# A change to a kernel

A Trainium2 kernel in raw Bass. Each change is traced through the code before it is run; then its result is given, and at the end why.

## The inputs

The reference program's inputs, by name, type and shape:

~~~text
x: float32 [2, 256, 256]
ctx_1024: float32 [2, 4096, 256]
mask_BxS2_bk0: bool [2, 4096]
mask_BxS2_ik0: int32 [2, 4096]
L0_xattn_Wq: float32 [256, 256]
L0_xattn_bq: float32 [256]
L0_xattn_Wk: float32 [256, 256]
L0_xattn_bk: float32 [256]
L0_xattn_Wv: float32 [256, 256]
L0_xattn_bv: float32 [256]
L0_xattn_Wo: float32 [256, 256]
L0_xattn_bo: float32 [256]
L0_attn_scale1: float32 [256]
L0_attn_scale2: float32 [256]
L0_attn_gamma: float32 [256]
L0_attn_qkv_w: float32 [768, 256]
L0_attn_proj_w: float32 [256, 256]
L0_attn_proj_b: float32 [256]
L0_attn_conv1_w: float32 [512, 256]
L0_attn_conv1_b: float32 [512]
L0_attn_conv2_w: float32 [256, 512]
L0_attn_conv2_b: float32 [256]
L0_ffn_w1_w: float32 [1024, 256]
L0_ffn_w1_s: float32 [1024]
L0_ffn_w2_w: float32 [1024, 256]
L0_ffn_w2_s: float32 [1024]
L0_ffn_h1_w: float32 [1024, 1024]
L0_ffn_h1_s: float32 [1024]
L0_ffn_h2_w: float32 [1024, 1024]
L0_ffn_h2_s: float32 [1024]
L0_ffn_w3_w: float32 [256, 1024]
L0_ffn_w3_s: float32 [256]
L1_xattn_Wq: float32 [256, 256]
L1_xattn_bq: float32 [256]
L1_xattn_Wk: float32 [256, 256]
L1_xattn_bk: float32 [256]
L1_xattn_Wv: float32 [256, 256]
L1_xattn_bv: float32 [256]
L1_attn_Wq: float32 [256, 256]
L1_attn_Wk: float32 [256, 256]
L1_attn_Wv: float32 [256, 256]
L1_attn_gamma: float32 [1]
L1_ffn_gate_w: float32 [8, 256]
L1_ffn_w_gate: float32 [8, 128, 256]
L1_ffn_w_up: float32 [8, 128, 256]
L1_ffn_w_down: float32 [8, 256, 128]
L2_xattn_Wq: float32 [256, 256]
L2_xattn_bq: float32 [256]
L2_xattn_Wk: float32 [256, 256]
L2_xattn_bk: float32 [256]
L2_xattn_Wv: float32 [256, 256]
L2_xattn_bv: float32 [256]
L2_attn_W_k: float32 [256, 256]
L2_attn_W_v: float32 [256, 256]
L2_attn_W_o: float32 [256, 256]
L2_ffn_router_w: float32 [256, 8]
L2_ffn_router_b: float32 [8]
L2_ffn_routed_w1: float32 [8, 256, 128]
L2_ffn_routed_w3: float32 [8, 256, 128]
L2_ffn_routed_w2: float32 [8, 128, 256]
L2_ffn_shared_w1: float32 [2, 256, 128]
L2_ffn_shared_w3: float32 [2, 256, 128]
L2_ffn_shared_w2: float32 [2, 128, 256]
L3_xattn_q_w: float32 [256, 256]
L3_xattn_q_b: float32 [256]
L3_xattn_k_w: float32 [256, 256]
L3_xattn_k_b: float32 [256]
L3_xattn_v_w: float32 [256, 256]
L3_xattn_v_b: float32 [256]
L3_attn_Wq: float32 [256, 256]
L3_attn_Wk: float32 [256, 256]
L3_attn_Wv: float32 [512, 256]
L3_attn_Wg: float32 [512, 256]
L3_attn_Wo: float32 [256, 512]
L3_attn_gnorm_w: float32 [128]
L3_ffn_wq: float32 [256, 256]
L3_ffn_bq: float32 [256]
L3_ffn_wk: float32 [256, 256]
L3_ffn_bk: float32 [256]
L3_ffn_wv: float32 [256, 256]
L3_ffn_bv: float32 [256]
L3_ffn_wo: float32 [256, 256]
L3_ffn_bo: float32 [256]
L3_ffn_ln1_g: float32 [256]
L3_ffn_ln1_b: float32 [256]
L3_ffn_ln2_g: float32 [256]
L3_ffn_ln2_b: float32 [256]
L3_ffn_wr: float32 [256, 8]
L3_ffn_w1: float32 [8, 256, 1024]
L3_ffn_b1: float32 [8, 1024]
L3_ffn_w2: float32 [8, 1024, 256]
L3_ffn_b2: float32 [8, 256]
~~~

## The kernel

This version passes the check below. Parts that the changes do not touch are left out, as marked.

~~~python
import itertools
from contextlib import ExitStack
import numpy as np
import concourse.bass as bass
from concourse import mybir
ALU = mybir.AluOpType
ACT = mybir.ActivationFunctionType
F32 = mybir.dt.float32
BF16 = mybir.dt.bfloat16
U8 = mybir.dt.uint8
I32 = mybir.dt.int32
AX = mybir.AxisListType.X
T = 512
KEYS = 4096
BIG = float(2 ** 30)
MINUS2 = float(np.array([0xBF80BF80], np.uint32).view(np.float32)[0])
PACK = {
    "c": [("ident", 128), ("triu", 128), ("iota8", 32), ("ones", 128)],
    "s0": [("Wq", 512), ("Wk", 512), ("Wv", 512), ("Wo", 512), ("bq", 2), ("bk", 2), ("bv", 2), ("bo", 256)],
    "s1": [("qkv", 1536), ("proj", 512), ("conv1", 1024), ("conv2", 1024), ("s1", 2), ("s2", 2),
           ("gamma", 256), ("pb", 256), ("c1b", 4), ("c2b", 256), ("bd16", 128)],
    "s2": [("w1", 2048), ("w2", 2048), ("w3", 2048), ("w1s", 8), ("w2s", 8), ("h1s", 8), ("h2s", 8), ("w3s", 256)],
    "s2h": [(f"h{i}", 1024) for i in range(16)],
# ... lines 24 to 27 left out
    "s7": [("Wkp", 1024), ("Wk", 512), ("Wvp", 1024), ("Wo", 1024), ("bd32", 128), ("nsel", 128),
           ("dsel", 128), ("rows", 4)],
# ... lines 30 to 34 left out
    "s11": [("Wq", 1024), ("Wk", 1024), ("Wv", 512), ("Wo", 1024), ("bq", 4), ("bk", 4), ("bv", 256), ("bo", 256),
            ("g1", 2), ("b1n", 2), ("g2", 2), ("b2n", 2), ("wr", 16), ("b1", 64), ("b2", 256), ("dsel", 128),
# ... lines 37 to 39 left out
def places():
    at, where, span = 0, {}, {}
    for stage, entries in PACK.items():
        start = at
        for name, cols in entries:
            where[stage, name] = (at - start, cols)
            at += cols
        span[stage] = (start, at - start)
    return where, span, at
WHERE, SPAN, TOTAL = places()
class Silent:
    def then_inc(self, *a):
        return self
    def op(self, *a, **k):
        return self
    wait_ge = dma_start = matmul = transpose = activation = copy = mul = op
    tensor_scalar = tensor_tensor = tensor_copy = tensor_reduce = reciprocal = op
    memset = bn_stats = bn_aggr = scalar_tensor_tensor = op
class Program:
    def __init__(self, name, e, semaphore, at):
        self.name, self.e, self.semaphore, self.at = name, e, semaphore, at
        self.count, self.seen, self.latest = {}, {}, None
    def inc(self, what, *point, by=1):
        what = f"{self.name}_{what}"
        self.count[what] = self.count.get(what, 0) + by
# ... lines 65 to 70 stand in the diff
        self.at["end", self.name, stage] = self.latest
    def wait_ge(self, *points):
        need = {}
        for p in points:
            if p is None:
                continue
            what, value = self.at.get(p, (None, 0))
            assert what or type(self.e) is Silent, p
            if value > max(self.seen.get(what, 0), need.get(what, 0)):
                need[what] = value
        for what, value in need.items():
            self.seen[what] = value
            self.e.wait_ge(self.semaphore(what), value)
    def wait_last(self):
        what, value = self.latest
# ... lines 86 to 88 left out
class Banks:
    def __init__(self, has):
        self.has, self.busy, self.rings = has, {}, []
    def ring(self, *slots):
        self.rings.append(Ring(self, slots))
        return self.rings[-1]
# ... lines 95 to 100 left out
class Ring:
    def __init__(self, banks, slots):
        self.banks, self.slots, self.i = banks, slots, 0
    def take(self, use, *gone):
        slot = self.slots[self.i % len(self.slots)]
        self.i += 1
        before = [p for b in slot for p in self.banks.busy.get(b, ())]
        for b in slot:
            self.banks.busy[b] = gone
        assert self.banks.has.setdefault(use, slot) == slot, use
        return slot[0], before
def mm(te, o, pairs, first=True, final=True):
    n = len(pairs)
    for k, (l, r) in enumerate(pairs):
        last = te.matmul(o, l, r, start=first and k == 0, stop=final and k == n - 1, skip_group_check=True)
    return last
def mat(a, kt):
    return a.rearrange("p (k o) -> p k o", k=kt)
def tok(i):
    return slice(i * 128, i * 128 + 128)
def up8(a):
    return a.unsqueeze(2).to_broadcast([128, 4, 8])
def perceiver(nc, pack, x_in, ctx_n, ctx_t, mask0, mask1, rows9, out):
    with ExitStack() as ctx:
        def sb(name, shape, dt=F32):
            return ctx.enter_context(nc.sbuf_tensor(name, shape, dt))
        PS = ctx.enter_context(nc.psum_tensor("PS", [128, 8, 512], F32))
# ... lines 128 to 130 left out
        H = sb("H", [128, 4, 256])
        HT = sb("HT", [128, 2, 512])
        CST = sb("CST", [128, SPAN["c"][1]])
        SM = sb("SM", [128, 1200])
        AR = sb("AR", [128, 15640])
        CNf = CN[:].rearrange("p a b -> p (a b)")
        CTf = CT[:].rearrange("p a b -> p (a b)")
        Hf = H[:].rearrange("p a b -> p (a b)")
        named, at, has = {}, {}, {}
# ... lines 140 to 143 left out
        def view(base, off, *shape):
            n = int(np.prod(shape))
            a = base[:, off:off + n]
            if len(shape) == 2:
                a = a.rearrange("p (a b) -> p a b", b=shape[1])
            if len(shape) == 3:
                a = a.rearrange("p (a b c) -> p a b c", b=shape[1], c=shape[2])
            if len(shape) == 4:
                a = a.rearrange("p (a b c d) -> p a b c d", b=shape[1], c=shape[2], d=shape[3])
            return a
# ... lines 154 to 156 left out
        def sm(*shape):
            n = int(np.prod(shape))
            a = view(SM, sm_at[0], *shape)
            sm_at[0] += n
            assert sm_at[0] < 1150
            return a
        def placed(stage, base, off, first=None, end=None):
            names = [name for name, _ in PACK[stage]]
            a = names.index(first) if first else 0
            b = names.index(end) if end else len(names)
            lo = WHERE[stage, names[a]][0]
            hi = WHERE[stage, names[b]][0] if b < len(names) else SPAN[stage][1]
# ... lines 169 to 172 left out
            start = SPAN[stage][0]
            return got, (base[:, off:off + hi - lo], pack[:, start + lo:start + hi])
# ... lines 175 to 178 left out
        banks = Banks(has)
        PB = banks.ring((0,), (1,), (2,), (3,), (4,), (5,))
        def bank(*use):
            return PS[:, banks.of(*use)[0], :]
        KEEP = CST[:, 0:256].bitcast(BF16)
        def keep_pe(pe, n, *name, b=None):
# ... lines 185 to 187 left out
            for _ in range(n):
# ... lines 189 to 196 left out
        def warm(ac, func):
            ac.wait_ge(("one",), ("warmed", warmed[0] - 1) if warmed[0] else None)
            ac.e.activation(one, one, func).then_inc(*ac.inc("warm", "warmed", warmed[0]))
            warmed[0] += 1
        def end_act(ac, stage):
            warm(ac, ACT.Sqrt)
            ac.end(stage)
        def norm_dve(dv, s, src, dst, mv, rs, *points, name="h", scale=1.0, eps=1e-5):
            ve = dv.e
            dv.wait_ge(*points)
            ve.tensor_scalar(rs, mv[:, :, 1], scale, eps, ALU.mult, ALU.add).then_inc(*dv.inc("norm", name + "_var", s))
            dv.wait_ge((name + "_var", s))
            ve.reciprocal(rs, rs).then_inc(*dv.inc("norm", name + "_inv", s))
            for i in range(4):
                dv.wait_ge((name + "_rs", s))
                ve.tensor_scalar(dst[:, i, :], src[:, i, :], mv[:, i, 0:1], rs[:, i:i + 1], ALU.subtract,
                                 ALU.mult).then_inc(*dv.inc("norm", name, s, i))
        def stats_dve(dv, s, src, st, mv, i, name, *points):
            dv.wait_ge(*points)
            dv.e.bn_stats(st[:, i, :], src[:, i, :]).then_inc(*dv.inc("norm", name + "_st", s, i))
            dv.wait_ge((name + "_st", s, i))
            dv.e.bn_aggr(mv[:, i, :], st[:, i, :]).then_inc(*dv.inc("norm", name + "_mv", s, i))
        def norm_act(ac, s, rs, name="h"):
# ... lines 220 to 225 left out
        def rms_act(ac, s, name, src, junk, ss, rs, *points):
            for i in range(4):
                ac.wait_ge(*points[i])
                ac.e.activation(junk[:, i, :], src[:, i, :], ACT.Square, accum_out=ss[:, i:i + 1]).then_inc(
# ... lines 230 to 232 left out
        def rms_dve(dv, s, name, src, dst, ss, rs):
# ... lines 234 to 238 left out
            for i in range(4):
                dv.wait_ge((name + "_rs", s))
                ve.tensor_scalar(dst[:, i, :], src[:, i, :], rs[:, i:i + 1], None, ALU.mult).then_inc(
                    *dv.inc("norm", name, s, i))
        def turn_pe(pe, s, name, src, rows, gone):
            for i in range(4):
                b, before = PB.take((name, s, i), *gone(i))
                pe.wait_ge(*before, (rows, s, i), ("cst",))
                pe.e.transpose(PS[:, b, 0:128], src[:, i, 0:128], ident)
                pe.e.transpose(PS[:, b, 128:256], src[:, i, 128:256], ident).then_inc(
                    *pe.inc("turned", name + "_ps", s, i))
        def turn_out(pr, s, name, dst, which):
            for i in range(which, 4, 2):
                pr.wait_ge((name + "_ps", s, i))
                copy = pr.e.copy if which else pr.e.tensor_copy
                copy(dst[:, :, tok(i)], bank(name, s, i)[:, 0:256].rearrange("p (k t) -> p k t", k=2)).then_inc(
# ... lines 255 to 257 left out
        def add_row_pool(pl, s, row, *points):
            for i in range(4):
                pl.wait_ge(*points)
                pl.e.tensor_tensor(X[:, i, :], X[:, i, :], row, ALU.add).then_inc(*pl.inc("row", "row", s, i))
        def add_x_dve(dv, s, i, use, *points):
            dv.wait_ge(*points)
# ... lines 264 to 292 left out
        def job_halves(kind, n):
            if kind == "k":
                b2, m, c = KEY_JOBS[n]
                s0 = b2 * KEYS + c * 512
# ... lines 297 to 300 left out
        def job_half_pe(pe, ring, kind, n, half):
            cols, pairs, first, final = job_halves(kind, n)[half]
# ... lines 303 to 314 left out
        def job_act(ac, kind, n):
# ... lines 316 to 321 left out
            else:
# ... lines 323 to 325 left out
                ac.e.copy(v[:, :, :, 0:16], ps.rearrange("p (y h r) -> p y h r", y=2, r=16)).then_inc(
# ... lines 327 to 330 left out
        def job_pool(pl, kind, n):
# ... lines 332 to 338 left out
            ge.tensor_tensor(r, r, p[:, 0, :], ALU.subtract).then_inc(*pl.inc("split", "rest", 9, n))
# ... lines 340 to 342 left out
            ge.tensor_tensor(p[:, 2, :], r, p[:, 1, :], ALU.subtract).then_inc(*pl.inc("split", "p2", 9, n))
# ... lines 344 to 351 left out
        def jobs_pool(pl, place, *points):
            for kind, n in JOBS[place]:
                if kind == "k":
                    pl.wait_ge(*points)
                job_pool(pl, kind, n)
        def job_sp(sp, kind, n):
            if kind == "k":
                b2, m, c = KEY_JOBS[n]
                sp.wait_ge(("p2", 9, n))
                sp.e.dma_start(kd9[:, b2, m * 128:m * 128 + 128, c * 512:c * 512 + 512].rearrange("s p t -> p s t"),
                               KP9[n % 2]).then_inc(*sp.lands(f"k_out{n % 2}", "stored", kind, n))
# ... lines 363 to 375 left out
        def begin_act(ac, s, rs, name="h"):
# ... lines 377 to 414 left out
        def xattn(s, W, scale, places, masked):
# ... lines 416 to 421 left out
            OT, CX = HT, Hf.rearrange("p (k t) -> p k t", k=2)
# ... lines 423 to 427 left out
            def pe_part(pe):
# ... lines 429 to 471 left out
                src, Wf, ready = OT, Wv, [("ot", s, i) for i in range(4)]
                if project:
# ... lines 474 to 478 left out
                    src, Wf, ready = CX, mat(W["Wo"], 2), [("cx", s, m) for m in range(2)]
                for i in range(4):
                    b, before = PB.take(("y", s, i), ("x", s, i))
                    pe.wait_ge(*before, *ready)
                    mm(te, PS[:, b, 0:256], [(src[:, kt, tok(i)], Wf[:, kt, :]) for kt in range(2)]).then_inc(
# ... lines 484 to 554 left out
            def act_part(ac):
                ae = ac.e
# ... lines 557 to 564 left out
                for m in range(2):
                    ac.wait_ge(("q2_ps", s, m), ("qt", s, 0), ("qt", s, 1))
                    ae.copy(QN[:, m, :], bank("q2", s, m)).then_inc(*ac.inc("proj", "qn", s, m))
                for what, i, c in xattn_steps():
# ... lines 569 to 572 left out
                    if what == "exps":
                        o = S[i % 2][:, c * 1024:c * 1024 + 1024]
                        ac.wait_ge(("nb", s, i))
                        ae.activation(o, o, ACT.Exp, bias=nb[:, i:i + 1], accum_out=rs[:, i, c:c + 1]).then_inc(
                            *ac.inc("exp", "e", s, i, c))
                    if what == "turn" and c % 2 == 1:
                        ac.wait_ge(("pt_ps", s, i, c), mix_before(i, c), ("q2_ps", s, 1))
                        ae.copy(PT[(i * 8 + c) % 4], bank("pt", s, i, c)).then_inc(*ac.inc("turn", "pt", s, i, c))
# ... lines 581 to 599 left out
        def sync_0(sp):
            se = sp.e
            se.dma_start(*cst_load).then_inc(*sp.lands("cst", "cst"))
            se.dma_start(X[:], x_in.rearrange("b (i p) d -> p (b i) d", p=128)).then_inc(*sp.lands("x_in", "x_in"))
            se.dma_start(*w0_load).then_inc(*sp.lands("w0", "w", 0))
            for b in range(2):
                se.dma_start(MW[b], mask0[b:b + 1, :].partition_broadcast(128)).then_inc(*sp.lands(f"mu{b}", "mu", b))
                for q in range(4 * b, 4 * b + 4):
                    se.dma_start(CT[:, :, q * 1024:q * 1024 + 1024], ctx_t[:, :, q * 1024:q * 1024 + 1024]).then_inc(
# ... lines 609 to 611 left out
            se.dma_start(*w9_load).then_inc(*sp.lands("w9", "w", 9))
            se.dma_start(MI9.rearrange("p (b t) -> p b t", b=2), mask1.rearrange("b (p t) -> p b t", p=128)).then_inc(
# ... lines 614 to 616 left out
            se.dma_start(*qkv_load).then_inc(*sp.lands("w1", "w", 1))
            sp.wait_ge(("bound", 1, 7))
            se.dma_start(*s1_load).then_inc(*sp.lands("w1b", "wb", 1))
# ... lines 620 to 641 left out
        w1 = [("w", 1), ("wb", 1)]
        bm = [(b, m) for b in range(2) for m in range(2)]
        def pe_1(pe):
# ... lines 645 to 649 left out
            for m in range(2):
                b, before = PB.take(("q", 1, m), ("qsq", 1, m))
                pe.wait_ge(*before, *zt, *w1)
# ... lines 653 to 666 left out
            for b2, m in bm:
                q = QF1[:, m, b2 * 256:b2 * 256 + 256]
                b, before = PB.take(("at", 1, b2, m), ("at", 1, b2, m))
                pe.wait_ge(*before, ("km", 1, b2, m), ("ks", 1, b2, m), ("q", 1, 0), ("q", 1, 1))
# ... lines 671 to 674 left out
            for i in range(4):
# ... lines 676 to 678 left out
                pe.wait_ge(*before, ("at", 1, i // 2, 0), ("at", 1, i // 2, 1))
# ... lines 680 to 695 left out
        def dve_1(dv):
            ve = dv.e
            after(dv, 1)
            norm_dve(dv, 1, X, Z1, xmv, s1_rs[1], *x_norm(1), name="z", scale=256.0, eps=0.0)
            def scaled(name, col):
                for i in range(4):
                    for kt in range(2):
                        dv.wait_ge((name + "_ps", 1, i), *w1)
# ... lines 704 to 710 left out
            for b2, m in bm:
# ... lines 712 to 718 left out
                ve.tensor_scalar(KS1[:, b2, m, :], W1["bd16"], c, None, ALU.mult).then_inc(
                    *dv.inc("mixed", "ks", 1, b2, m))
            for b2, m in bm:
                ps, t = bank("at", 1, b2, m), tmp1[:, b2, m * 256:m * 256 + 256]
# ... lines 723 to 727 left out
                ve.tensor_tensor(OT1[:, m, b2 * 256:b2 * 256 + 256], ps[:, 0:256], t, ALU.mult).then_inc(
                    *dv.inc("mixed", "at", 1, b2, m))
# ... lines 730 to 734 left out
                ve.tensor_tensor(y, y, HB1[:, i, :], ALU.add).then_inc(*dv.inc("proj", "yh", 1, i))
# ... lines 736 to 746 left out
        def act_1(ac):
            ae = ac.e
            begin_act(ac, 1, s1_rs[1], "z")
            norm_act(ac, 1, s1_rs[0])
            warm(ac, ACT.Exp)
            jobs_act(ac, JOBS["t1"])
            for m in range(2):
                ac.wait_ge(("q_ps", 1, m))
                ae.activation(QF1[:, m, :], bank("q", 1, m), ACT.Square).then_inc(*ac.inc("square", "qsq", 1, m))
                ac.wait_ge(("qsq", 1, m))
                ae.activation(QF1[:, m, :], QF1[:, m, :], ACT.Exp, scale=-0.5).then_inc(*ac.inc("exp", "q", 1, m))
            for i in range(4):
                ac.wait_ge(("kv_ps", 1, i))
                ae.activation(KV1[:, i, 0:256], bank("kv", 1, i)[:, 0:256], ACT.Square).then_inc(
                    *ac.inc("square", "ksq", 1, i))
                ac.wait_ge(("ksq", 1, i))
                ae.activation(KV1[:, i, 0:256], KV1[:, i, 0:256], ACT.Exp, scale=-0.5).then_inc(*ac.inc("exp", "k", 1, i))
            warm(ac, ACT.Sqrt)
# ... lines 765 to 767 left out
            warm(ac, ACT.Gelu)
            jobs_act(ac, JOBS["t1b"])
            for m in range(4):
                ac.wait_ge(("hd_ps", 1, m), *[("at", 1, b2, m2) for b2, m2 in bm])
                ae.activation(HD1[:, m, :], bank("hd", 1, m), ACT.Gelu, bias=W1["c1b"][:, m:m + 1]).then_inc(
                    *ac.inc("gelu", "hd", 1, m))
            end_act(ac, 1)
        def pool_1(pl):
            ge = pl.e
            pl.wait_ge(*w1)
            ge.tensor_tensor(W1["pb"], W1["pb"], W1["gamma"], ALU.mult).then_inc(*pl.inc("row", "pbg", 1))
            ge.tensor_tensor(W1["c2b"], W1["c2b"], W1["gamma"], ALU.mult).then_inc(*pl.inc("row", "c2g", 1))
            for i in range(4):
                pl.wait_ge(("h", 1, i), ("pbg", 1))
                ge.tensor_tensor(HB1[:, i, :], H[:, i, :], W1["pb"], ALU.add).then_inc(*pl.inc("row", "hb", 1, i))
            jobs_pool(pl, "b1", *[("zt", 1, i, 1) for i in range(4)])
            jobs_pool(pl, "t1")
            for i in range(4):
                pl.wait_ge(("yh", 1, i), *[("z2", 1, j) for j in range(4)])
                ge.tensor_tensor(Y1[:, i, :], Y1[:, i, :], X[:, i, :], ALU.add).then_inc(*pl.inc("row", "xy", 1, i))
            for i in range(4):
                pl.wait_ge(("xy", 1, i), ("c2g", 1))
                ge.tensor_tensor(Y1[:, i, :], Y1[:, i, :], W1["c2b"], ALU.add).then_inc(*pl.inc("row", "xyb", 1, i))
            jobs_pool(pl, "t1b")
# ... lines 792 to 809 stand in the diff
                    *pe.inc("proj", "g_ps", 2, m))
                b, before = PB.take(("u", 2, m), ("h0", 2, m))
# ... lines 812 to 830 stand in the diff
            ve = dv.e
# ... lines 832 to 842 stand in the diff
                    *dv.inc("proj", "y", 2, i))
                dv.wait_ge(("y", 2, i))
                ve.tensor_tensor(X[:, i, :], X[:, i, :], H[:, i, :], ALU.add).then_inc(*dv.inc("x", "x", 2, i))
                x_done(dv, 2, i, ("x", 2, i))
            dv.end(2)
        def act_2(ac):
            ae = ac.e
            begin_act(ac, 2, s2_rs)
# ... lines 851 to 868 stand in the diff
            pl.end(2)
        W3, w3_load = placed("s3", AR, 4096)
        def sync_2(sp):
            se = sp.e
# ... lines 873 to 893 stand in the diff
        def sync_3(sp):
            jobs_sp(sp, "b3", "t3")
            load_context(sp, 3, 1)
            sp.wait_ge(("pt_ps", 3, 2, 7))
            sp.e.dma_start(*w4_load).then_inc(*sp.lands("w4", "w", 4))
            load_context(sp, 6, 0)
        sm_begin()
        s4_rs = sm(4)
        FT4, GT4 = view(AR, 0, 2, 512), view(AR, 1024, 2, 512)
        HV4 = view(AR, 2048, 4, 256)
        P4, PT4 = view(AR, 3072, 4, 256), view(AR, 4096, 4, 256)
        mx4, nb4, sum4, ri4 = sm(4), sm(4), sm(4), sm(4)
        fg4 = [("f", 0), ("f", 1), ("g", 0), ("g", 1)]
        def pe_4(pe):
# ... lines 908 to 911 left out
            for n, m in fg4:
                w = mat(W4["Wq" if n == "f" else "Wk"], 2)
# ... lines 914 to 917 left out
            for i in range(4):
                b, before = PB.take(("v", 4, i), ("v", 4, i))
                pe.wait_ge(*before)
                mm(te, PS[:, b, 0:256], [(HT[:, kt, tok(i)], mat(W4["Wv"], 2)[:, kt, :]) for kt in range(2)]).then_inc(
# ... lines 922 to 934 left out
        def evict_4(pr, which):
            copy = pr.e.copy if which else pr.e.tensor_copy
            for n, m in fg4[which::2]:
                pr.wait_ge((n + "_ps", 4, m))
                copy((FT4 if n == "f" else GT4)[:, m, :], bank(n, 4, m)).then_inc(*pr.inc("proj", n, 4, m))
            for i in range(which, 4, 2):
                pr.wait_ge(("v_ps", 4, i))
                copy(HV4[:, i, :], bank("v", 4, i)[:, 0:256]).then_inc(*pr.inc("proj", "v", 4, i))
        def turned_4(pr, which):
            copy = pr.e.copy if which else pr.e.tensor_copy
            for i in range(which, 4, 2):
                pr.wait_ge(("pt_ps", 4, i))
                copy(PT4[:, i, :], bank("pt", 4, i)[:, 0:256]).then_inc(*pr.inc("turn", "pt", 4, i))
# ... lines 948 to 971 left out
        def act_4(ac):
            begin_act(ac, 4, s4_rs)
            warm(ac, ACT.Exp)
# ... lines 975 to 990 left out
        def sync_4(sp):
            after(sp, 4)
            sp.e.dma_start(*w5_load).then_inc(*sp.lands("w5", "w", 5))
            jobs_sp(sp, "b4", "t4")
        def first_of_max_dve(dv, s, name, src, top, w, m, oh, *points):
            ve = dv.e
            dv.wait_ge(*points)
            ve.tensor_reduce(top, src, AX, ALU.max).then_inc(*dv.inc("route", name + "_top", s))
            dv.wait_ge((name + "_top", s))
            ve.tensor_tensor(w, src, up8(top), ALU.is_equal).then_inc(*dv.inc("route", name + "_eq", s))
# ... lines 1001 to 1013 left out
        def logits_dve(dv, s, lg, row=None):
# ... lines 1015 to 1027 left out
        def rows8_dve(dv, s, dst):
            dv.wait_ge(("rt_ps", s))
            dv.e.tensor_copy(dst, PS[0:8, banks.of("rt", s)[0], :]).then_inc(*dv.inc("route", "rt", s))
        ACC = [PS[:, 6 + i // 2, (i % 2) * 256:(i % 2) * 256 + 256] for i in range(4)]
        def experts(s, W, n, n_gated, R, RT, work, gate_first):
# ... lines 1033 to 1071 left out
            def dve_part(dv):
                ve = dv.e
                rows8_dve(dv, s, RT)
                for e in range(n):
                    g, h, rb = GB[e % 2], HB[e % 3], RB[e % 2]
                    h_free = ("down", s, e - 3) if e > 2 else None
                    if gate_first:
                        dv.wait_ge(("g_ps", s, e), ("rb", s, e), gate_gone(e - 2) if e > 1 else None)
                        ve.tensor_tensor(g, bank("g", s, e), rb, ALU.mult).then_inc(*dv.inc("expert", "g", s, e))
                        dv.wait_ge(("u_ps", s, e), h_free)
# ... lines 1082 to 1084 left out
                    else:
                        dv.wait_ge(("u_ps", s, e), ("g", s, e), h_free)
# ... lines 1087 to 1096 left out
            def act_part(ac):
                ae = ac.e
                for e in range(n):
                    g, rb = GB[e % 2], RB[e % 2]
                    if e < n_gated:
                        ac.wait_ge(("rb_ps", s, e), row_gone(e - 2) if e > 1 else None)
                        ae.copy(rb, bank("rb", s, e)).then_inc(*ac.inc("expert", "rb", s, e))
                    if gate_first:
                        ac.wait_ge(("g", s, e))
                        ae.activation(g, g, ACT.Silu).then_inc(*ac.inc("expert", "silu", s, e))
                    else:
                        ac.wait_ge(("g_ps", s, e), gate_gone(e - 2) if e > 1 else None)
                        ae.activation(g, bank("g", s, e), ACT.Silu).then_inc(*ac.inc("expert", "g", s, e))
# ... lines 1110 to 1112 left out
        lg5, top5, eq5, m5, oh5 = sm(4, 8), sm(4), sm(4, 8), sm(4), sm(4, 8)
# ... lines 1114 to 1147 left out
        def sync_5(sp):
            after(sp, 5)
            sp.e.dma_start(*w6_load).then_inc(*sp.lands("w6", "w", 6))
# ... lines 1151 to 1153 left out
        def sync_6(sp):
# ... lines 1155 to 1157 left out
            sp.e.dma_start(*w7_load).then_inc(*sp.lands("w7", "w", 7))
        ROWS = (0, 0, 0, 1, 1, 2)
        COLS = (0, 1, 2, 0, 1, 0)
        def split_r_dve(dv, key, x, r, bias, scale, *points):
            dv.wait_ge(*points)
            dv.e.tensor_scalar(r, x, bias, scale, ALU.add, ALU.mult).then_inc(*dv.inc("split", "r", *key))
        def split_p0_act(ac, key, p, r, *points):
            ac.wait_ge(("r", *key), *points)
            ac.e.copy(p, r).then_inc(*ac.inc("split", "p0", *key))
        def split_d_dve(dv, key, p, r):
            dv.wait_ge(("p0", *key))
            dv.e.tensor_tensor(r, r, p, ALU.subtract).then_inc(*dv.inc("split", "rest", *key))
        def split_p1_act(ac, key, p, r):
            ac.wait_ge(("rest", *key))
            ac.e.copy(p, r).then_inc(*ac.inc("split", "p1", *key))
        def split_p2_pool(pl, key, p, r, p1):
            pl.wait_ge(("p1", *key))
            pl.wait_last()
            pl.e.tensor_tensor(p, r, p1, ALU.subtract).then_inc(*pl.inc("split", "p2", *key))
# ... lines 1177 to 1198 left out
        def attention(s, QP, KP, VP, CTX, PT, RC, dsel, scale, ready, out, extra=(None, None), free=None):
# ... lines 1200 to 1246 left out
            def act_part(ac):
                for what, u in attention_steps():
                    b2, g, cols = of_unit(u)
                    if what == "score":
                        for y in range(2):
                            b = banks.of("st", s, u, y)[0]
                            ac.wait_ge(("st_ps", s, u), ("mix", s, u - R) if u >= R else None)
                            ac.e.activation(PT[u % R][:, 2 * y:2 * y + 2, :], PS[:, b:b + 2, :], ACT.Exp,
                                            scale=scale).then_inc(*ac.inc("exp", "e", s, u, y))
# ... lines 1256 to 1274 left out
        def values_dve(dv, s, VP, row=None):
# ... lines 1276 to 1279 left out
                    dv.e.tensor_copy(by_head(VP[:, n, :]), p).then_inc(*dv.inc("proj", "v", s, n))
# ... lines 1281 to 1378 left out
        def sync_7(sp):
            se = sp.e
# ... lines 1381 to 1455 left out
        M_ROWS = [slice(64 * e, 64 * e + 49) for e in range(2)]
        R_ROWS = [slice(64 * e, 64 * e + 50) for e in range(2)]
# ... lines 1458 to 1467 left out
        AHEAD = 10
# ... lines 1469 to 1524 left out
        def pe_9(pe):
# ... lines 1526 to 1531 left out
            def best(g, e, b, y):
                b2, pr, _ = of_pair(g // 8)
# ... lines 1534 to 1537 left out
            def score_bank(p, s, e):
                ring = SR9 if 8 * p + s // 2 + AHEAD < 128 else LR9
# ... lines 1540 to 1542 left out
            def score(p, s, e, b, z, rest):
                _, pr, cols = of_pair(p)
                rows, keys = (R_ROWS[e], KR_9[p % 3]) if rest else (M_ROWS[e], KM9[p % 4])
# ... lines 1546 to 1548 left out
            def best_beside(g, e, p, s):
                b, bs = best_bank(g, e), score_bank(p, s, 1 - e)
                for y in range(2):
                    z = best(g, e, b, y)
                    score(p, s, 1 - e, bs, y, 0)
                    last = score(p, s, 1 - e, bs, y, 1)
# ... lines 1555 to 1601 left out
            for what, n, k in pair_steps():
# ... lines 1603 to 1617 left out
                if what == "mix":
                    p, s = n // 16, n % 16
                    b2, pr, _ = of_pair(p)
# ... lines 1621 to 1627 left out
        def dve_9(dv):
# ... lines 1629 to 1650 left out
            def turn_rows(p):
                _, pr, cols = of_pair(p)
# ... lines 1653 to 1655 left out
                    ve.tensor_copy(QQ9[r, pr, 1, cols], bank("rows", p)[:, 0:128].bitcast(BF16)[r, :]).then_inc(
                        *dv.inc("turn", "mrow", 9, p))
# ... lines 1658 to 1661 left out
            for what, n, k in itertools.chain(start_steps(), pair_steps()):
# ... lines 1663 to 1670 left out
                if what == "finish":
                    b2, pr, _ = of_pair(n)
# ... lines 1673 to 1686 left out
        def act_9(ac):
            ae = ac.e
# ... lines 1689 to 1746 left out
        def fetch_m(sp, p, *points):
            b2, pr, _ = of_pair(p)
# ... lines 1749 to 1758 left out
        def fetch_r(sp, p, *points):
            b2, pr, _ = of_pair(p)
# ... lines 1761 to 1770 left out
        def sync_9(sp):
            se = sp.e
# ... lines 1773 to 1916 left out
        def turned_out_10(pr, which):
            copy = pr.e.copy if which else pr.e.tensor_copy
# ... lines 1919 to 1922 left out
        def act_10(ac):
            ae = ac.e
# ... lines 1925 to 1956 left out
        ER = [view(CTf, 0, 4096), view(CTf, 8192, 4096), view(AR, 11100, 4096), view(CTf, 4096, 4096)]
        def load_expert(sp, e, *points):
            s0 = SPAN["s11e"][0] + e * 4096
# ... lines 1960 to 1994 left out
        B11 = banks.ring((0, 1, 2, 3), (4, 5, 6, 7))
# ... lines 1996 to 2018 left out
        def pe_11(pe):
# ... lines 2020 to 2062 left out
            for n in range(7):
                first = n + 1 if n < 3 else 4 if n == 3 else n + 1
# ... lines 2065 to 2067 left out
            for what, e in expert_steps():
# ... lines 2069 to 2089 left out
                if what == "hidden":
                    w1 = mat(ER[e % 4][:, 0:2048], 2)
# ... lines 2092 to 2097 left out
                if what == "result":
                    w2 = mat(ER[e % 4][:, 2048:4096], 8)
# ... lines 2100 to 2255 left out
        def act_11(ac):
            ae = ac.e
# ... lines 2258 to 2270 left out
            for i in (1, 3):
                for kt in range(2):
                    ac.wait_ge(("ht_ps", "11b", i))
                    ae.activation(HT[:, kt, tok(i)], bank("ht", "11b", i)[:, tok(kt)], ACT.Identity,
                                  scale=W11["g2"][:, kt:kt + 1], bias=W11["b2n"][:, kt:kt + 1]).then_inc(
# ... lines 2276 to 2278 left out
            for what, e in expert_steps():
                p = e % 2
                if what == "dispatch":
                    for kt in range(2):
                        ac.wait_ge(("bt_ps", e), ("hh_ps", e - 2, 1) if e > 1 else ("y_ps", 11, 3))
                        ae.activation(BT11[p][:, kt, :], bank("bt", e)[:, tok(kt)], ACT.Identity,
                                      scale=W11["g2"][:, kt:kt + 1], bias=W11["b2n"][:, kt:kt + 1]).then_inc(
# ... lines 2286 to 2310 left out
        def sync_11(sp):
            se = sp.e
# ... lines 2313 to 2395 left out
        def _(eng):
            sync_program(Program("sp", eng, semaphore, at))
        @block.tensor
        def _(eng):
            tensor_program(Program("pe", eng, semaphore, at))
        @block.vector
        def _(eng):
            vector_program(Program("dve", eng, semaphore, at))
        @block.scalar
        def _(eng):
            scalar_program(Program("act", eng, semaphore, at))
        @block.gpsimd
        def _(eng):
# ... lines 2409 to 2470 left out
def _pack(a):
# ... lines 2472 to 2520 left out
    b2 = np.zeros((128, 256), np.float32)
# ... lines 2522 to 2529 left out
    for stage, entries in PACK.items():
        for name, cols in entries:
            o, _ = WHERE[stage, name]
# ... lines 2533 to 2562 left out
~~~

## The check

Each version is built for the chip and then run in the instruction-level simulator with its race detector on. The run must end, and the outputs must be finite and agree with the reference within bounds. A version can fail by a data race, a semaphore race, a deadlock, NaN or inf, wrong values, a read of memory that it has not written, or a refusal by the build. The simulator fills memory that was never written with NaN and refuses most reads of bytes that still belong to an earlier tile. The race detector takes semaphore waits and drains, with what follows from them, as order. Queue order serves between TensorE's matmuls and transposes, except in the row-tile case below; on another engine it does not order a compute instruction's write after an earlier compute instruction's read, whatever the distance. It also counts as data races, when nothing orders them, two engines on one PSUM bank and 32-partition quadrant, reads included; two matmuls from different row tiles of one tiling mode into one bank and quadrant; and two Pool instructions in which different Q7 cores both read or both write the same 16 partitions, the cores being counted from each operand's start partition. A wait on an engine's compute instruction covers its earlier compute instructions. Most reads of SBUF or PSUM bytes last written under another tensor's name are refused, padding included.

## Change 1, to the kernel above

~~~diff
--- before.py
+++ after.py
@@ -65,6 +65,10 @@
         assert self.at.get(point, (what,))[0] == what, point
         self.latest = self.at[point] = (what, self.count[what])
         return self.semaphore(what), by
+    def marks(self, what, points):
+        for p in points:
+            made = self.inc(what, *p, by=int(p == points[0]))
+        return made[0], 1
     def lands(self, what, *point):
         return self.inc(what, *point, by=16)
     def end(self, stage):
@@ -792,18 +796,33 @@
             pl.end(1)
         sm_begin()
         s2_rs = sm(4)
+        WS5, WS2 = sm(4, 128), sm(4, 128)
+        WS1 = view(HT[:].rearrange("p a b -> p (a b)"), 0, 4, 128)
         W2 = {}
         for name, cols in PACK["s2"]:
             W2[name] = AR[:, 8192 + WHERE["s2", name][0]:8192 + WHERE["s2", name][0] + cols]
-        hA2, hB2 = view(AR, 0, 8, 512), view(AR, 4096, 8, 512)
-        w12, w22, w32 = mat(W2["w1"], 2), mat(W2["w2"], 2), mat(W2["w3"], 8)
-        HW2 = [Hf.rearrange("p (a b) -> p a b", b=128)] + [view(AR, 8192 + 1024 * k, 8, 128) for k in range(4)]
+        hA2, hB2 = view(AR, 0, 8, 512), view(AR, 8192, 8, 512)
+        w12, w22, w32 = mat(W2["w1"], 2), mat(W2["w2"], 2), view(AR, 6144, 8, 256)
+        HW2 = [[view(AR, at + 512 * k, 4, 128) for k in range(4)] for at in (6144, 4096)]
+        RS1, RS6, RS7 = view(Hf, 0, 4, 256), view(AR, 12288, 4, 256), view(AR, 13312, 4, 256)
+        UP2 = (0, 4, 1, 5, 2, 6, 3, 7)
+        ST2 = banks.ring(*[(k,) for k in range(8)])
+        def half(l, j):
+            return slice(256 * (j ^ l), 256 * (j ^ l) + 256)
+        def quarters(l, a, k0=0, k1=4):
+            return [a[:, 4 * i + k0:4 * i + k1, half(l, j)] for i in range(2) for j in range(2)]
+        def places_2(l, m):
+            return [(hB2, hA2)[l][:, m + 4 * i, half(l, j)] for i in range(2) for j in range(2)]
+        def rows_2(l, part, ks=range(4)):
+            if l == 0:
+                return [("h0", 2, k + 4 * (part > 20)) for k in ks]
+            return [("h1", {11: 12, 12: 11, 21: 22, 22: 21}[part], k) for k in ks]
         def pe_2(pe):
             te = pe.e
             begin_pe(pe, 2)
             turn_all(pe, 2, "ht", H, "h")
             jobs_pe(pe, "t2")
-            for m in range(8):
+            for m in UP2:
                 b, before = PB.take(("g", 2, m), ("g", 2, m))
                 pe.wait_ge(*before, *ht_all(2), ("w12", m // 2))
                 mm(te, PS[:, b, :], [(w12[:, kt, tok(m)], HT[:, kt, :]) for kt in range(2)]).then_inc(
@@ -812,19 +831,35 @@
                 pe.wait_ge(*before)
                 mm(te, PS[:, b, :], [(w22[:, kt, tok(m)], HT[:, kt, :]) for kt in range(2)]).then_inc(
                     *pe.inc("proj", "u_ps", 2, m))
-            src, dst = hA2, hB2
+            def product(b, weights, rows, first, final):
+                return mm(te, PS[:, b, 0:256], [(weights[:, k, :], rows[:, k, :]) for k in range(4)], first, final)
             for l in range(2):
-                for m in range(8):
-                    b, before = PB.take(("l", 2, l, m), (f"h{l + 1}", 2, m))
-                    pe.wait_ge(*before, ("hw", l * 8 + m), *[(f"h{l}", 2, k) for k in range(8)])
-                    w = HW2[(l * 8 + m) % 5]
-                    mm(te, PS[:, b, :], [(w[:, kt, :], src[:, kt, :]) for kt in range(8)]).then_inc(
-                        *pe.inc("proj", "l_ps", 2, l, m))
-                src, dst = dst, src
+                B11, B12, B21, B22 = quarters(l, (hA2, hB2)[l])
+                for m in range(4):
+                    A11, A12, A21, A22 = HW2[m % 2]
+                    b5, before = ST2.take(("m5", l, m), (f"h{l + 1}", 12, m), ("u", l, m))
+                    pe.wait_ge(*before, ("ws5", l, m), *rows_2(l, 22))
+                    product(b5, WS5, B22, True, False).then_inc(*pe.inc("proj", "m5_ps", l, m))
+                    b2, before = ST2.take(("m2", l, m), (f"h{l + 1}", 21, m), ("t", l, m))
+                    pe.wait_ge(*before, ("ws2", l, m), *rows_2(l, 11))
+                    product(b2, WS2, B11, True, False).then_inc(*pe.inc("proj", "m2_ps", l, m))
+                    b1, before = ST2.take(("m1", l, m), ("c22", l, m))
+                    pe.wait_ge(*before, ("ws1", l, m), *[("rs1", l, k) for k in range(4)])
+                    product(b1, WS1, RS1, True, False).then_inc(*pe.inc("proj", "m1_ps", l, m))
+                    pe.wait_ge(("m25", l, m), *[("rs4", l, k) for k in range(4)])
+                    product(b2, A22, B21, False, True).then_inc(*pe.inc("proj", "c21_ps", l, m))
+                    pe.wait_ge(("m5", l, m), *[("rs3", l, k) for k in range(4)])
+                    product(b5, A11, B12, False, True).then_inc(*pe.inc("proj", "c12_ps", l, m))
+                    pe.wait_ge(("m1", l, m), ("ws6", l, m), *[("rs6", l, k) for k in range(4)])
+                    product(b1, A21, RS6, False, True).then_inc(*pe.inc("proj", "c22_ps", l, m))
+                    b7, before = ST2.take(("m7", l, m), ("c11", l, m))
+                    pe.wait_ge(*before, ("ws7", l, m), *[("rs7", l, k) for k in range(4)])
+                    product(b7, A12, RS7, True, True).then_inc(*pe.inc("proj", "m7_ps", l, m))
             for i in range(4):
                 b, before = PB.take(("y", 2, i), ("y", 2, i))
-                pe.wait_ge(*before, ("w3", 2), *[("h2", 2, k) for k in range(8)])
-                mm(te, PS[:, b, 0:256], [(src[:, m, tok(i)], w32[:, m, :]) for m in range(8)]).then_inc(
+                pe.wait_ge(*before, ("w3", 2), *[("h2", part, k) for part in ((12, 22), (11, 21))[i // 2]
+                                                 for k in range(4)])
+                mm(te, PS[:, b, 0:256], [(hA2[:, m, tok(i)], w32[:, m, :]) for m in range(8)]).then_inc(
                     *pe.inc("proj", "y_ps", 2, i))
             pe.end(2)
         def dve_2(dv):
@@ -832,11 +867,100 @@
             after(dv, 2)
             norm_dve(dv, 2, X, H, xmv, s2_rs, *x_norm(2))
             turn_out(dv, 2, "ht", HT, 0)
-            for m in range(8):
+            def weights_52(l, m):
+                A11, A12, A21, A22 = HW2[m % 2]
+                l0, m0 = (l, m - 1) if m else (0, 3)
+                dv.wait_ge(("hw", l, m, 0), ("m5_ps", l0, m0) if l or m else None)
+                ve.tensor_tensor(WS5, A11, A12, ALU.add).then_inc(*dv.inc("weights", "ws5", l, m))
+                dv.wait_ge(("hw", l, m, 1), ("m2_ps", l0, m0) if l or m else None)
+                ve.tensor_tensor(WS2, A21, A22, ALU.add).then_inc(*dv.inc("weights", "ws2", l, m))
+            def weights_1(l, m):
+                A11, A12, A21, A22 = HW2[m % 2]
+                l0, m0 = (l, m - 1) if m else (0, 3)
+                dv.wait_ge(("hw", l, m, 0), ("hw", l, m, 1), ("m1_ps", l0, m0) if l or m else ("u_ps", 2, 7))
+                ve.tensor_tensor(WS1, A11, A22, ALU.add).then_inc(*dv.inc("weights", "ws1", l, m))
+            def weights_67(l, m):
+                A11, A12, A21, A22 = HW2[m % 2]
+                dv.wait_ge(("ws5", l, m), ("ws2", l, m))
+                ve.tensor_tensor(A21, A21, A11, ALU.subtract).then_inc(*dv.inc("weights", "ws6", l, m))
+                ve.tensor_tensor(A12, A12, A22, ALU.subtract).then_inc(*dv.inc("weights", "ws7", l, m))
+            def sums_1(l, k0, k1):
+                B11, _, _, B22 = quarters(l, (hA2, hB2)[l], k0, k1)
+                dv.wait_ge(*rows_2(l, 11, range(k0, k1)), *rows_2(l, 22, range(k0, k1)), ("m1_ps", 0, 3) if l else None)
+                ve.tensor_tensor(RS1[:, k0:k1, :], B11, B22, ALU.add).then_inc(
+                    *dv.marks("rows", [("rs1", l, k) for k in range(k0, k1)]))
+            def sums_67(l, k0, k1):
+                B11, B12, B21, B22 = quarters(l, (hA2, hB2)[l], k0, k1)
+                dv.wait_ge(*[p for part in (11, 12) for p in rows_2(l, part, range(k0, k1))],
+                           ("c22_ps", 0, 3) if l else None)
+                ve.tensor_tensor(RS6[:, k0:k1, :], B11, B12, ALU.add).then_inc(
+                    *dv.marks("rows", [("rs6", l, k) for k in range(k0, k1)]))
+                dv.wait_ge(*[p for part in (21, 22) for p in rows_2(l, part, range(k0, k1))],
+                           ("m7_ps", 0, 3) if l else None)
+                ve.tensor_tensor(RS7[:, k0:k1, :], B21, B22, ALU.add).then_inc(
+                    *dv.marks("rows", [("rs7", l, k) for k in range(k0, k1)]))
+            def difference_4(l, k0, k1):
+                B11, _, B21, _ = quarters(l, (hA2, hB2)[l], k0, k1)
+                dv.wait_ge(("rs7", l, k0))
+                ve.tensor_tensor(B21, B21, B11, ALU.subtract).then_inc(
+                    *dv.marks("rows", [("rs4", l, k) for k in range(k0, k1)]))
+            def difference_3(l, k0, k1):
+                _, B12, _, B22 = quarters(l, (hA2, hB2)[l], k0, k1)
+                dv.wait_ge(("rs6", l, k0))
+                ve.tensor_tensor(B12, B12, B22, ALU.subtract).then_inc(
+                    *dv.marks("rows", [("rs3", l, k) for k in range(k0, k1)]))
+            for m in UP2:
                 dv.wait_ge(("g", 2, m), ("u_ps", 2, m), ("w2s", 2))
                 ve.scalar_tensor_tensor(out=hA2[:, m, :], in0=bank("u", 2, m), scalar=W2["w2s"][:, m:m + 1],
-                                        in1=hB2[:, m, :], op0=ALU.mult, op1=ALU.mult).then_inc(
+                                        in1=hA2[:, m, :], op0=ALU.mult, op1=ALU.mult).then_inc(
                     *dv.inc("proj", "h0", 2, m))
+                if m >= 4:
+                    sums_1(0, m - 4, m - 3)
+                    sums_67(0, m - 4, m - 3)
+                    difference_4(0, m - 4, m - 3)
+                    difference_3(0, m - 4, m - 3)
+                if m == 6:
+                    weights_52(0, 0)
+                    weights_67(0, 0)
+            weights_1(0, 0)
+            for l in range(2):
+                for m in range(4):
+                    last = l == 1 and m == 3
+                    c11, c12, c21, c22 = places_2(l, m)
+                    if l == 1 and m == 0:
+                        sums_67(1, 0, 3)
+                        difference_4(1, 0, 3)
+                    dv.wait_ge(("m2_ps", l, m), ("m5", l, m))
+                    ve.tensor_tensor(c12, bank("m2", l, m)[:, 0:256], c12, ALU.add).then_inc(
+                        *dv.inc("hidden", "m25", l, m))
+                    if l == 1 and m == 0:
+                        sums_67(1, 3, 4)
+                        difference_4(1, 3, 4)
+                        difference_3(1, 3, 4)
+                        difference_3(1, 0, 3)
+                    dv.wait_ge(("m1_ps", l, m), ("m25", l, m))
+                    ve.tensor_tensor(c11, bank("m1", l, m)[:, 0:256], c12, ALU.subtract).then_inc(
+                        *dv.inc("hidden", "m1", l, m))
+                    dv.wait_ge(("c21_ps", l, m), ("m1", l, m))
+                    ve.tensor_tensor(c11, bank("m2", l, m)[:, 0:256], c11, ALU.add).then_inc(
+                        *dv.inc("hidden", "t", l, m))
+                    if not last:
+                        weights_52(*((l, m + 1) if m < 3 else (1, 0)))
+                    dv.wait_ge(("c12_ps", l, m))
+                    ve.tensor_tensor(c22, bank("m5", l, m)[:, 0:256], c12, ALU.subtract).then_inc(
+                        *dv.inc("hidden", "u", l, m))
+                    if not last:
+                        weights_1(*((l, m + 1) if m < 3 else (1, 0)))
+                    dv.wait_ge(("c22_ps", l, m), ("u", l, m))
+                    ve.tensor_tensor(c22, bank("m1", l, m)[:, 0:256], c22, ALU.add).then_inc(
+                        *dv.inc("hidden", "c22", l, m))
+                    if l == 0 and m == 3:
+                        sums_1(1, 0, 4)
+                    if not last:
+                        weights_67(*((l, m + 1) if m < 3 else (1, 0)))
+                    dv.wait_ge(("m7_ps", l, m), ("t", l, m))
+                    ve.tensor_tensor(c11, bank("m7", l, m)[:, 0:256], c11, ALU.add).then_inc(
+                        *dv.inc("hidden", "c11", l, m))
             for i in range(4):
                 dv.wait_ge(("y_ps", 2, i))
                 ve.tensor_tensor(H[:, i, :], bank("y", 2, i)[:, 0:256], W2["w3s"], ALU.mult).then_inc(
@@ -851,18 +975,29 @@
             warm(ac, ACT.Silu)
             turn_out(ac, 2, "ht", HT, 1)
             jobs_act(ac, JOBS["t2"])
-            for m in range(8):
+            for m in UP2:
                 ac.wait_ge(("g_ps", 2, m), ("w2s", 2))
-                ae.activation(hB2[:, m, :], bank("g", 2, m), ACT.Silu, scale=W2["w1s"][:, m:m + 1]).then_inc(
+                ae.activation(hA2[:, m, :], bank("g", 2, m), ACT.Silu, scale=W2["w1s"][:, m:m + 1]).then_inc(
                     *ac.inc("gelu", "g", 2, m))
-            dst = hB2
+            warm(ac, ACT.Gelu)
             for l in range(2):
-                for m in range(8):
-                    ac.wait_ge(("l_ps", 2, l, m), *[(f"h{l}", 2, k) for k in range(8)])
-                    ae.activation(dst[:, m, :], bank("l", 2, l, m), ACT.Gelu,
-                                  scale=W2["h1s" if l == 0 else "h2s"][:, m:m + 1]).then_inc(
-                        *ac.inc("gelu", f"h{l + 1}", 2, m))
-                dst = hA2
+                for m in range(4):
+                    c11, c12, c21, c22 = places_2(l, m)
+                    scale = W2["h1s" if l == 0 else "h2s"]
+                    ac.wait_ge(("m5_ps", l, m))
+                    ae.copy(c12, bank("m5", l, m)[:, 0:256]).then_inc(*ac.inc("gelu", "m5", l, m))
+                    ac.wait_ge(("c21_ps", l, m))
+                    ae.activation(c21, bank("m2", l, m)[:, 0:256], ACT.Gelu, scale=scale[:, m + 4:m + 5]).then_inc(
+                        *ac.inc("gelu", f"h{l + 1}", 21, m))
+                    ac.wait_ge(("c12_ps", l, m), ("u", l, m))
+                    ae.activation(c12, bank("m5", l, m)[:, 0:256], ACT.Gelu, scale=scale[:, m:m + 1]).then_inc(
+                        *ac.inc("gelu", f"h{l + 1}", 12, m))
+                    ac.wait_ge(("c22", l, m))
+                    ae.activation(c22, c22, ACT.Gelu, scale=scale[:, m + 4:m + 5]).then_inc(
+                        *ac.inc("gelu", f"h{l + 1}", 22, m))
+                    ac.wait_ge(("c11", l, m))
+                    ae.activation(c11, c11, ACT.Gelu, scale=scale[:, m:m + 1]).then_inc(
+                        *ac.inc("gelu", f"h{l + 1}", 11, m))
             end_act(ac, 2)
         def pool_2(pl):
             jobs_pool(pl, "b2", *ht_all(2))
@@ -873,21 +1008,24 @@
             s0 = SPAN["s2"][0]
             after(sp, 2)
             src, dst = pack[:, s0:s0 + 4096].rearrange("p (a b) -> p a b", a=4), view(AR, 8192, 4, 1024)
-            for q in range(4):
+            for q in (0, 2, 1, 3):
                 se.dma_start(dst[:, :, 256 * q:256 * q + 256], src[:, :, 256 * q:256 * q + 256]).then_inc(
                     *sp.lands(f"w12_{q}", "w12", q))
                 if q == 0:
                     se.dma_start(AR[:, 14336:8192 + SPAN["s2"][1]], pack[:, s0 + 6144:s0 + SPAN["s2"][1]]).then_inc(
                         *sp.lands("w2s", "w2s", 2))
-            se.dma_start(AR[:, 12288:14336], pack[:, s0 + 4096:s0 + 6144]).then_inc(*sp.lands("w23", "w3", 2))
             jobs_sp(sp, "b2", "t2")
-            for n in range(16):
-                sp.wait_ge(("ht_ps", 2, 3) if n == 0 else ("u_ps", 2, 7) if n < 5 else
-                           ("l_ps", 2, (n - 5) // 8, (n - 5) % 8))
-                s0 = SPAN["s2h"][0] + n * 1024
-                se.dma_start(HW2[n % 5].rearrange("p a b -> p (a b)"), pack[:, s0:s0 + 1024]).then_inc(
-                    *sp.lands(f"hw{n % 5}", "hw", n))
-            sp.wait_ge(("l_ps", 2, 1, 7))
+            for n in range(8):
+                l, m = n // 4, n % 4
+                if n > 1:
+                    sp.wait_ge(("m7_ps", (n - 2) // 4, (n - 2) % 4))
+                for i in range(2):
+                    at = SPAN["s2h"][0] + (8 * l + m + 4 * i) * 1024
+                    se.dma_start(AR[:, (6144, 4096)[m % 2] + 1024 * i:(6144, 4096)[m % 2] + 1024 * i + 1024],
+                                 pack[:, at:at + 1024]).then_inc(*sp.lands(f"hw{m % 2}{i}", "hw", l, m, i))
+            sp.wait_ge(("m7_ps", 1, 2))
+            se.dma_start(AR[:, 6144:8192], pack[:, s0 + 4096:s0 + 6144]).then_inc(*sp.lands("w23", "w3", 2))
+            sp.wait_ge(("m7_ps", 1, 3))
             se.dma_start(*w3_load).then_inc(*sp.lands("w3", "w", 3))
         xattn_3 = xattn(3, W3, 1.0, (5906, 10002, 0), False)
         W4, w4_load = placed("s4", AR, 5906)
~~~

### Trace

1. The diff, hunk by hunk.
 - `marks`: one real increment by 1, and several points recorded at the same count.
 - Stage 2 setup: `WS5`, `WS2` in SM (512 columns each), `WS1` in HT columns 0–511, `hB2` moved to AR 8192–12287, `w32` at AR 6144, two weight slots at AR 6144 and 4096, `RS1` in H, `RS6` and `RS7` at AR 12288 and 13312, ring `ST2` over all eight banks.
 - `pe_2`: seven products per row pair instead of two eight-step groups, order `UP2`.
 - `dve_2`: sums of weights and rows, plus the combinations out of PSUM.
 - `act_2`: gate into `hA2`, a copy of `m5`, four Gelu activations per m.
 - `sync_2`: load order (0, 2, 1, 3), eight pairs of weight loads, `w3` late, the `s3` load after `("m7_ps", 1, 3)`.

2. `marks`. For `sums_1(0, 0, 1)` there is one point, by 1. For `sums_1(1, 0, 4)` the first point adds 1 and the next three add 0, so all four carry one count. The call returns `made[0], 1`, which matches the single hardware increment. This agrees with the count.

3. SBUF placement. w1 and w2 occupy AR 8192–12287, the same bytes as the new `hB2`. The first write there is `ae.copy(c12, ...)` after `("m5_ps", 0, 0)`. That product waits `rows_2(0, 22)`, which is h0 of 4..7, and h0 of 7 follows `("u_ps", 2, 7)`, the last reader of w1 and w2. The small scales sit at AR 14336, above RS7's end at 14336. `WS1` waits `("u_ps", 2, 7)` before overwriting HT, and `RS1` follows h0 and therefore the transposes of H. SM grows by 1024 columns; the base from `sm_begin` is left out, and the builder asserts below 1150.

4. Weight slots. Pair n=0 fills AR 6144–8191: A11 and A12 in the first 1024 columns, A21 and A22 in the second. n=1 fills 4096–6143. n=2 waits `("m7_ps", 0, 0)`, the last PE use of slot 0; the DVE reads precede it through `ws7`. n=7 waits `("m7_ps", 1, 1)`. `w3` goes to 6144 after `("m7_ps", 1, 2)`, the last use of slot 0. The `s3` load starts at 4096 after the last use of slot 1. Each hw semaphore gets its next 16 only after the earlier value was waited on by DVE. These accesses are ordered.

5. In-place operands. Does `weights_67` overwrite A21 too early? It waits `ws5` and `ws2`, the earlier reads, and `("ws6", l, m)` is awaited by the A21 product. `difference_4` waits `rs7`, and `difference_3` waits `rs6`, so B21 and B12 change after their sums are read. PE waits `rs4` and `rs3` before using them. Closed by those waits.

6. Halves. For l=1, `half` swaps, so input part 11 is the bytes written as c12, and `rows_2` maps 11 to 12 and 21 to 22. The final rows i<2 use columns 0–255, which for l=1 are parts 12 and 22, as the y wait names. Consistent.

7. Deadlock at the layer change. PE (1, 0) waits m5 on h1 part 21, and m2 on h1 part 12; both come from ACT at (0, 3). m1 waits `sums_1(1, 0, 4)`, issued on DVE right after c22 of (0, 3). The second m2 product waits `rs4`, which DVE issues after `m25` and after c11 of (0, 3). ACT's copy of `m5` for (1, 0) comes after its c11 of (0, 3), which needs `("m7_ps", 0, 3)` only. The chain advances.

8. Banks, l=0, m=0: m5, m2, m1, m7 take banks 0–3; m=1 takes 4–7; m=2 returns to 0–3 and waits the `gone` points. The m5 bank is read by ACT's copy, then by DVE's `u` and ACT's Gelu. Can the last two meet? ACT waits `("c12_ps", l, m), ("u", l, m)`, so DVE is finished first. PE's second write to m5 waits `("m5", l, m)`. Ordered.

9. The m2 bank. Its first reader is `m25` on DVE, and PE's second product waits `m25`. After `c21_ps` there are two readers:
 - ACT: `ac.wait_ge(("c21_ps", l, m))` then `ae.activation(c21, bank("m2", l, m)[:, 0:256], ACT.Gelu, ...)`.
 - DVE: `dv.wait_ge(("c21_ps", l, m), ("m1", l, m))` then `ve.tensor_tensor(c11, bank("m2", l, m)[:, 0:256], c11, ALU.add)`, which signals `t`.

 Does anything order them? ACT's preceding instruction is the `m5` copy, with a wait on `m5_ps`; it knows nothing of `t`. ACT's wait on `u` comes only after this Gelu. DVE's `m1` is its own point, after `m1_ps` and `m25`; neither depends on h part 21. The ring entry `(f"h{l + 1}", 21, m), ("t", l, m)` orders only the bank's next user. Both instructions are therefore released by the same PE increment, on the same bank, all four quadrants.

10. Is a pair of reads harmless? The Trainium skill, on PSUM, says that ScalarE and VectorE reading one bank and quadrant at once raises a collision and mostly gives wrong data, reads against reads included. The check counts reads too. The pair recurs for all eight (l, m).

11. The m1 bank is read by DVE alone and the second PE write waits `m1`. The m7 bank has one DVE reader. The y banks wait the former users' `gone` points. No further conflict appears there.

12. Weighing: space, values, loads and waiting cycles close on the printed lines. The unordered pair on the m2 bank is present at the first m of the first layer, on every schedule, since no wait chain joins the two. The forecast is a PSUM bank race between ACT's part-21 Gelu and DVE's `t` addition.

Verdict before the run: it fails with a data race (chance of passing: 4 in 100).

### Result

The version failed with a data race.

~~~text
PsumBankConflict: PSUM bank conflict (core 0): DVE READ(PS) and the earlier Activation READ(PS) both use PSUM bank 1, partitions 0-31, and nothing orders them: the earlier instruction is Activation instruction #97 and engine DVE is only synchronized with Activation instructions through #96.
Prior Instruction I-12181 : ACT Activation wait:S[pe_proj]>=49 out=[dt.float32@AR_set+10240:[[15640, 128], [1, 256]]] in=[dt.float32@PS_set+512:[[4096, 128], [1, 256]], 0, dt.float32@AR_set+14356:[[15640, 128], [1, 1]], 0] func=ActivationFunctionType.Gelu  update:S[act_gelu]++1
Current Instruction I-9603 : DVE TensorTensor wait:S[dve_hidden]>=2 out=[dt.float32@AR_set+8192:[[15640, 128], [1, 256]]] in=[dt.float32@PS_set+512:[[4096, 128], [1, 256]], dt.float32@AR_set+8192:[[15640, 128], [1, 256]]] op=AluOpType.add  update:S[dve_hidden]++1
~~~

## Trying a fix

Step 9 found this fault: Activation #97 is the part-21 Gelu (pe_proj>=49) and the DVE add waits only dve_hidden>=2, both reading bank 1. One reader must wait; ACT is chosen, since it awaits DVE's next point `u` anyway. No other printed bank shows this slip.

~~~diff
--- before.py
+++ after.py
@@ -987,5 +987,5 @@
                     ac.wait_ge(("m5_ps", l, m))
                     ae.copy(c12, bank("m5", l, m)[:, 0:256]).then_inc(*ac.inc("gelu", "m5", l, m))
-                    ac.wait_ge(("c21_ps", l, m))
+                    ac.wait_ge(("c21_ps", l, m), ("t", l, m))
                     ae.activation(c21, bank("m2", l, m)[:, 0:256], ACT.Gelu, scale=scale[:, m + 4:m + 5]).then_inc(
                         *ac.inc("gelu", f"h{l + 1}", 21, m))
~~~

The Gelu now starts after `t` has read the m2 bank, for all eight (l, m). `t` needs only the `m5` copy, earlier ACT results and PE points, so no cycle appears, also at layer 1, m 0. No count or space changes. The remaining risk is a second fault behind the first, in left-out lines or in the values; the products and their combinations recount correctly. Chance of passing: 86 in 100.

The patched version passed the check.

The run confirms that `("t", l, m)` in ACT's wait cures the race without a cycle; it was not run on a chip. It gives up the overlap of the two reads. DVE could instead wait for `(f"h{l + 1}", 21, m)` before `t`. "DVE's next point `u`" is inexact: `weights_52` usually signals `ws5` and `ws2` between. The forecast's "only" leaves out DVE's own `("m1", l, m)`. That the DVE add "waits only dve_hidden>=2" is also wrong: the code makes it wait for `("c21_ps", l, m)` too, but that is a PE point and does not order it against ACT's read.

## Why change 1 failed

The deciding rule is the check's: two engines on one PSUM bank and 32-partition quadrant, reads included, need an order. Before the change, each `l` bank had one reader, ACT's Gelu. After it, ACT's part-21 Gelu and DVE's `t` addition both read the m2 bank, and neither waited for the other.

A chip can return wrong data if the two reads overlap: the Trainium skill's PSUM page reports a collision error for ScalarE and VectorE reads of one bank and quadrant. This kernel on a chip: not run.

The trace in hindsight. The trace's forecast was right. Step 9 decided it, with the exact pair and bank; step 10 supplied the rule that reads count.

Step 7: "which needs `("m7_ps", 0, 3)` only" is false, as DVE's `c11` waits `("m7_ps", l, m), ("t", l, m)`. Step 7 also says `rs4` is issued "after `m25`". That holds for k=3 only; `difference_4(1, 0, 3)` is issued before `m25`. Step 4 says that DVE's reads of the slot precede `m7_ps` "through `ws7`". At (0, 0) `weights_1` is issued after `weights_67`, so its reads of A11 and A22 are covered by `ws1`, which the m1 product waits for, and not by `ws7`; the order still holds.

Step 9: "released by the same PE increment" is too strong, as DVE also waits `("m1", l, m)`.

The patched version settles the remaining doubts on space, values and waiting cycles for the simulator. Step 3's SM total rested on the left-out base.

To carry over. When a change gives one PSUM bank and quadrant a second reader on another engine, check that some chain of waits puts one read after the other's completion; a shared wait on the matmul, or listing both as `gone` for the bank's next user, does not order them.
